# A change to a kernel

A Trainium2 kernel in raw Bass. Each change is traced through the code before it is run; then its result is given, and at the end why.

## The inputs

From the reference program:

~~~python
kernel_name = 'mk_perceiver_d1_seqx_r8_464c55'
~~~

The reference program's inputs, by name, type and shape:

~~~text
x: float32 [2, 32, 512]
ctx_4096: float32 [2, 512, 512]
L0_xattn_W_lin1: float32 [64, 256]
L0_xattn_b_lin1: float32 [64]
L0_xattn_W_lin2: float32 [64, 256]
L0_xattn_b_lin2: float32 [64]
L0_xattn_W_conv1: float32 [32, 64]
L0_xattn_W_conv2: float32 [64, 64]
L0_xattn_W_conv3: float32 [32, 128]
L0_attn_up_w: float32 [128, 512]
L0_attn_gate_w: float32 [128, 512]
L0_attn_local_point: float32 [128]
L0_attn_local_approx_output: float32 [512, 128]
L0_attn_fuse_weight: float32 [512, 128, 6]
L0_attn_discount_factor: float32 [6]
L0_attn_ffn_gate_w: float32 [1248, 512]
L0_attn_ffn_up_w: float32 [1248, 512]
L0_attn_ffn_down_w: float32 [512, 1248]
L0_ffn_weight: float32 [512, 512]
L0_ffn_lora_A: float32 [8, 512, 16]
L0_ffn_lora_B: float32 [8, 16, 512]
L0_ffn_gw1: float32 [32, 512]
L0_ffn_gb1: float32 [32]
L0_ffn_ln_gamma: float32 [32]
L0_ffn_ln_beta: float32 [32]
L0_ffn_gw2: float32 [8, 32]
L0_ffn_gb2: float32 [8]
~~~

## The kernel

This version passes the check below. Parts that the changes do not touch are left out, as marked.

~~~python
import concourse.bass as bass
from concourse import mybir
from contextlib import ExitStack
F32 = mybir.dt.float32
F16 = mybir.dt.float16
BF16 = mybir.dt.bfloat16
I32 = mybir.dt.int32
ALU = mybir.AluOpType
ACT = mybir.ActivationFunctionType
AX = mybir.AxisListType.X
P = 128
B, C, N = 2, 32, 512
K = 10
LEFT = K // 2
M = 4
BITS = 10
NK = N // P
PB = 3
SLOT = 32
BLOCKS = 43
PIECES = 4
PTS = BLOCKS * PB
PTS_LAST = N - (PIECES - 1) * PTS
COLS = BLOCKS * SLOT
NC = BLOCKS * K
STEPS = 2 * B * PIECES
PERMS = ([2, 0, 3, 1], [1, 3, 0, 2])
THIRDS = [(0, 16), (16, 16), (32, 11)]
FSW = LEFT + PIECES * PTS + K
OUT_CH = [C, 2 * C]
QBUF = 5
LINE = list(range(2 * B * PIECES))
# ... lines 33 to 42 stand in the diff
               if max(LINE.index(g) - (2 if g % PIECES else 1), 0 if g < PIECES else FEATURES_AT[g // PIECES - 1]) == t]
              for t in range(LAST_STEP + 1)]
def piece_at(t):
    return LINE[t] if 0 <= t < len(LINE) else None
def pieces_up_to(t):
    return sum(g is not None for g in LINE[:max(t + 1, 0)])
def fresh(t):
    ahead = piece_at(t + 1)
    return t in FEATURES_AT and ahead is not None and ahead == PIECES * (1 + FEATURES_AT.index(t))
def value_chunks(g):
    first = B * PIECES
# ... lines 54 to 62 left out
T = B * C
# ... lines 64 to 66 left out
CONST_WIDTHS = [("own", PB), ("i10", K), ("negblk", P), ("posblk", P), ("eps", 1), ("nhalf", 1), ("point", 32),
                ("digit_w", 16), ("rep", P), ("mean0", P), ("mean1", P), ("ones", P), ("off", PB)]
CONST_AT = {name: (sum(w for _, w in CONST_WIDTHS[:i]), w) for i, (name, w) in enumerate(CONST_WIDTHS)}
CONST_W = sum(w for _, w in CONST_WIDTHS)
def gate_up(banks, j):
    n = FBANKS[j][1]
    if j == 2:
        return banks[6][0:T, 0:n], banks[6][0:T, n:2 * n]
    return banks[2 + 2 * j][0:T, 0:n], banks[3 + 2 * j][0:T, 0:n]
def perceiver_layer(nc, x, coords, consts, ident, wlin, wconv, blin, wc3, upgate, local, fuse, gate, up, ffn2a, ffn2b,
                    moe1, moe2, moe3, rowc, gw2, out):
    ctx = ExitStack()
    with ctx:
        def sb(name, shape, dt=F32):
            return ctx.enter_context(nc.sbuf_tensor(name, shape, dt))
        def sem(name):
            return ctx.enter_context(nc.semaphore(name))
        def view(t, p0, np_, off, dims):
            base = t[p0:p0 + np_, :]
            return bass.AP(base.tensor, base.offset + off, [list(base.ap[0])] + [list(d) for d in dims])
# ... lines 87 to 90 left out
        id_sb = sb("id_sb", [P, P])
# ... lines 92 to 94 left out
        x_sb = sb("x_sb", [C, B, N])
# ... lines 96 to 99 left out
        wc3_sb = sb("wc3_sb", [64, 3, C])
# ... lines 101 to 108 left out
        hs = sb("hs", [P, 2 * PTS * K])
# ... lines 110 to 113 left out
        fs = sb("fs", [P, B * FSW])
        f4 = sb("f4", [P, B * PIECES * PTS])
# ... lines 116 to 124 left out
        hm = sb("hm", [P, 2 * PTS])
# ... lines 126 to 131 left out
        mv = sb("mv", [P, 16])
# ... lines 133 to 135 left out
        ft = [sb("ft0", [C, B, N]), sb("ft1", [C, B, N]), sb("ft2", [2 * C, B, N])]
# ... lines 137 to 152 left out
        lw = [t[:, 0:8 * 256].bitcast(BF16) for t in (vt, hs)]
        def laid_over(t, *shapes):
            at, tiles = 0, []
            for parts, *dims in shapes:
                w = 1
                for d in dims:
                    w *= d
                v = t[0:parts, at:at + w]
                tiles.append(v if len(dims) == 1 else v.rearrange("p (a b) -> p a b", a=dims[0]))
                at += w
            return tiles
        moe1_w = E * R + 32
        fuse_sb, moe2_sb, moe3_sb, moe1_sb = laid_over(oh[:, :].bitcast(F32), (P, (G + 1) * N), (P, NK * N), (P, N),
                                                       (P, NK * moe1_w))
        up_sb, = laid_over(qbd[:, :].bitcast(F32), (P, NK * F))
# ... lines 168 to 175 stand in the diff
        edf = sb("edf", [P, G])
        rst = sb("rst", [T, 16])
        s_ps = ctx.enter_context(nc.psum_tensor("s_ps", [P, 3 * 512], F32))
        v_ps = ctx.enter_context(nc.psum_tensor("v_ps", [P, 2 * 512], F32))
        mt_ps = ctx.enter_context(nc.psum_tensor("mt_ps", [P, 512], F32))
        r_ps = ctx.enter_context(nc.psum_tensor("r_ps", [P, 512], F32))
        z_ps = ctx.enter_context(nc.psum_tensor("z_ps", [P, 512], F32))
        banks = [s_ps[:, 0:512], s_ps[:, 512:1024], s_ps[:, 1024:1536], v_ps[:, 0:512], v_ps[:, 512:1024],
                 mt_ps[:, :], r_ps[:, :], z_ps[:, :]]
        def later_bank_at(i):
            n = LATER_ORDER.index(i)
            return (0, 1, 2, 3, 4, 5)[n] if n < 6 else (3, 4, 5)[n % 3]
        def later_bank(i):
            return banks[later_bank_at(i)]
        ld_first = sem("ld_first")
        ld_const = sem("ld_const")
        ld_graph = sem("ld_graph")
        ld_ffn = sem("ld_ffn")
# ... lines 194 to 199 stand in the diff
        pool_step = sem("pool_step")
        pads_set = sem("pads_set")
        scaled_co = sem("scaled_co")
        co_turned = sem("co_turned")
        digits_ready = sem("digits_ready")
# ... lines 205 to 214 left out
        var_ready = sem("var_ready")
# ... lines 216 to 224 left out
        sorted_ready = sem("sorted_ready")
# ... lines 226 to 236 left out
        sub_ready = sem("sub_ready")
# ... lines 238 to 247 left out
        hs_used = sem("hs_used")
# ... lines 249 to 254 left out
        h3_ready = sem("h3_ready")
        xn_ready = sem("xn_ready")
        xn_turned = sem("xn_turned")
        xnT_ready = sem("xnT_ready")
# ... lines 259 to 286 left out
        def wait_features(eng, g):
            eng.wait_ge(fs_ready, 2 * (g // PIECES + 1))
# ... lines 289 to 292 left out
        def windows_of(eng, g):
            lb, q = divmod(g, PIECES)
            b, first = lb % B, q * PTS
            near = view(fs, 0, P, b * FSW + first, [[PB, BLOCKS], [1, PB], [1, K]])
            mid = view(f4, 0, P, b * PIECES * PTS + first, [[PB, BLOCKS], [1, PB], [0, K]])
            dst = view(qc, 0, P, (g % QBUF) * COLS, [[SLOT, BLOCKS], [K, PB], [1, K]])
            return eng.tensor_tensor(dst, near, mid, ALU.subtract)
        def wait_windows(eng, g):
            lb, q = divmod(g, PIECES)
            if q:
                eng.wait_ge(q_ready, (PIECES - 1) * lb + q)
# ... lines 304 to 306 left out
        def _(sp):
            sp.dma_start(co_sb[:], coords).then_inc(ld_first, 16)
            sp.dma_start(x_sb[:], x).then_inc(ld_first, 16)
            sp.dma_start(id_sb[:], ident).then_inc(ld_first, 16)
            sp.dma_start(cst[:], consts).then_inc(ld_const, 16)
            sp.dma_start(wlin_sb[:], wlin).then_inc(ld_graph, 16)
            sp.dma_start(wconv_sb[:], wconv).then_inc(ld_graph, 16)
            sp.dma_start(blin_sb[:], blin).then_inc(ld_graph, 16)
            sp.dma_start(wc3_sb[:], wc3).then_inc(ld_graph, 16)
            sp.dma_start(upgate_sb[:], upgate).then_inc(ld_ffn, 16)
            sp.dma_start(local_sb[:], local).then_inc(ld_ffn, 16)
            sp.dma_start(gate_sb[:], gate).then_inc(ld_ffn, 16)
            sp.dma_start(rowc_sb[:], rowc).then_inc(ld_ffn, 16)
            sp.dma_start(gw2_sb[:], gw2).then_inc(ld_ffn, 16)
            sp.wait_ge(gathered, 4)
            sp.dma_start(fuse_sb, fuse).then_inc(ld_late, 16)
# ... lines 323 to 328 stand in the diff
            sp.dma_start(ffn2_sb[:, 0:(NF - 1) * N], ffn2a).then_inc(ld_down, 16)
            sp.dma_start(ffn2_sb[0:FCH[-1][1], (NF - 1) * N:NF * N], ffn2b).then_inc(ld_down, 16)
            sp.wait_ge(y_out, 1)
            sp.dma_start(out, xn2).then_inc(stored, 16)
            sp.wait_ge(stored, 16)
        @block.gpsimd
        def _(pool):
            step = [0]
            def link(ins):
                step[0] += 1
                ins.then_inc(pool_step, 1)
                pool.wait_ge(pool_step, step[0])
# ... lines 341 to 347 left out
            pool.memset(fs[:], 0.0).then_inc(pads_set, 1)
            pool.memset(f4[:], 0.0).then_inc(pads_set, 1)
# ... lines 350 to 353 left out
            def rstd(n, col, np_):
                pool.wait_ge(var_ready, n + 1)
                t, w = col
                link(pool.tensor_tensor(t, t, eps_of(np_, w), ALU.add))
                pool.tensor_tensor(t, t, half_of(np_, w), ALU.pow).then_inc(rstd_ready, 1)
# ... lines 359 to 365 left out
            def spread_max(g):
# ... lines 367 to 369 left out
                pool.tensor_tensor(view(md, 0, P, 0, [[K, BLOCKS], [1, K]]),
                                   view(mx, 0, P, 0, [[1, BLOCKS], [0, K]]),
                                   view(cst, 0, P, CONST_AT["i10"][0], [[0, BLOCKS], [1, K]]),
                                   ALU.mult).then_inc(md_ready, 1)
            rstd(0, (mv[0:C, 1:4:2], 2), C)
            pool.wait_ge(keys_ready, 1)
            for i in range(2 * M):
                at = CONST_AT["digit_w"][0] + (i % 2) * B * M + M + i // 2
                pool.tensor_scalar(lw[1][:, i * N:(i + 1) * N], src2, cst[:, at:at + 1], None, ALU.mult)\
                    .then_inc(late_weights_ready, 1)
            windows(1)
# ... lines 381 to 400 stand in the diff
            step = [0]
            def link(ins):
                step[0] += 1
                ins.then_inc(act_step, 1)
                act.wait_ge(act_step, step[0])
# ... lines 406 to 413 left out
            def repeated_features(lb):
                b = lb % B
                act.wait_ge(rep_ready, lb + 1)
                if lb >= 2:
                    act.wait_ge(q_ready, (PIECES - 1) * (lb - 1))
                    act.wait_ge(q_first_ready, lb - 1)
                    act.wait_ge(centre_ready, lb - 1)
                at = b * PIECES * PTS
                act.activation(f4[:, at:at + N], r_ps[:, :], ACT.Copy).then_inc(rep_used, 1)
                link(act.activation(f16h[:], r_ps[:, :], ACT.Copy))
                act.activation(f16f[:, 0:N], f16h[:], ACT.Copy).then_inc(rep_used, 1)
            def sorted_features(lb):
# ... lines 426 to 429 left out
                act.activation(view(gs, 0, P, 0, [[P, NK], [1, M], [M, C]]),
                               view(z_ps, 0, P, 0, [[P, NK], [C, M], [1, C]]), ACT.Copy).then_inc(turned_ready, 1)
                act.wait_ge(sorted_ready, lb + 1)
                at = b * FSW
                act.activation(fs[:, at + LEFT:at + LEFT + N], z_ps[:, :], ACT.Copy).then_inc(fs_ready, 1)
                act.activation(fs[:, at + LEFT + N:at + FSW], view(z_ps, 0, P, N - 1, [[0, FSW - LEFT - N]]),
                               ACT.Copy).then_inc(fs_ready, 1)
            def centre_part(lb):
# ... lines 438 to 442 left out
                act.activation(gc[:, b * 2 * PTS:b * 2 * PTS + w], z_ps[:, 0:w], ACT.Copy).then_inc(gc_ready, 1)
            def front(g, h):
# ... lines 445 to 447 left out
                act.activation(view(qbd, 32 * h, 32, (g % 2) * BLOCKS * P + 32 * h, [[P, BLOCKS], [1, SLOT]]),
                               view(qc, 32 * h, 32, (g % QBUF) * COLS, [[SLOT, BLOCKS], [1, SLOT]]),
                               ACT.Copy).then_inc(bd_act_ready, 1)
            def first_of_three(g):
# ... lines 452 to 455 left out
                act.activation(view(sc, 0, P, (g % 2) * NC, [[K, BLOCKS], [1, K]]),
                               view(s_ps, 0, P, 0, [[SLOT, BLOCKS], [1, K]]), ACT.Copy,
                               scale=cst[:, o:o + 1]).then_inc(part0_ready, 1)
            def exps(g):
                act.wait_ge(sub_ready, g + 1)
# ... lines 461 to 469 left out
            def probabilities(g):
# ... lines 471 to 474 left out
                for j in range(PB):
                    act.activation(view(px, 0, P, (g % 2) * COLS + j * K, [[SLOT, BLOCKS], [1, K]]),
                                   view(pn, 0, P, 0, [[K, BLOCKS], [1, K]]), ACT.Exp,
                                   bias=cst[:, o + j:o + j + 1]).then_inc(spread_ready, 1)
            def evacuate(g, j):
                lb, q = divmod(g, PIECES)
# ... lines 481 to 483 left out
                half = q // side if lb >= B else lb
                if lb >= B and q % side == 0 and j == 0:
                    act.wait_ge(hs_used, 2 * (lb - B) + 1 + half)
                p0 = oc * (q % side)
                act.wait_ge(h_ready, 3 * g + j + 1)
# ... lines 489 to 498 stand in the diff
            repeated_features(0)
            for i in RANKS_LATER[0]:
                count_smaller(8 + i // 2, later_bank(i))
            sorted_features(0)
# ... lines 503 to 508 left out
            for t in range(LAST_STEP + 1):
                ahead, now, last, second, third = (piece_at(t + i) for i in (1, 0, -1, -2, -3))
                feats = 1 + FEATURES_AT.index(t) if t in FEATURES_AT else None
                if last is not None:
                    first_of_three(last)
                if second is not None and not (t - 1 in FEATURES_AT and t - 1 not in TAIL_AT):
# ... lines 515 to 520 left out
                if third is not None:
                    evacuate(third, 0)
                    evacuate(third, 1)
                if second is not None:
                    probabilities(second)
                if ahead is not None and not fresh(t):
                    front(ahead, 0)
                urgent = feats and t in TAIL_AT
                if urgent:
# ... lines 530 to 532 left out
                if last is not None:
                    exps(last)
                if third is not None and not urgent:
                    evacuate(third, 2)
                if ahead is not None and not fresh(t):
                    front(ahead, 1)
                if feats and not urgent:
                    logs(last)
                    repeated_features(feats)
                if urgent:
# ... lines 543 to 551 stand in the diff
                act.wait_ge(gu_ready, j + 1)
                if j >= 1:
                    act.wait_ge(gu_used, j)
                act.activation(sig[:, 0:n], gate_up(banks, j)[0], ACT.Exp, scale=-1.0).then_inc(gu_exp, 1)
            act.wait_ge(top_exp_in, 1)
            act.activation(mo[:, 200:201], mo[:, 199:200], ACT.Exp).then_inc(top_exp, 1)
        @block.vector
        def _(dve):
            step = [0]
            def link(ins):
                step[0] += 1
                ins.then_inc(dve_step, 1)
                dve.wait_ge(dve_step, step[0])
            def mark(ins):
                step[0] += 1
                ins.then_inc(dve_step, 1)
            def settle():
                dve.wait_ge(dve_step, step[0])
            v = dve
            norm = [0]
            def wait_rstd():
                norm[0] += 1
                dve.wait_ge(rstd_ready, norm[0])
            dve.wait_ge(ld_first, 48)
            lo, hi, rng, rc, sca, er = (qs[:, i:i + 1] for i in range(6))
            link(v.tensor_reduce(lo, co_sb[:], AX, ALU.min))
            link(v.tensor_reduce(hi, co_sb[:], AX, ALU.max))
            link(v.tensor_tensor(rng, hi, lo, ALU.subtract))
            link(v.tensor_scalar(rng, rng, 1e-6, None, ALU.add))
            link(v.reciprocal(rc, rng))
            link(v.tensor_scalar(sca, rc, float(2 ** BITS - 1), None, ALU.mult))
            v.tensor_scalar(co_sb[:], co_sb[:], lo, sca, ALU.subtract, ALU.mult).then_inc(scaled_co, 1)
            def ln_stats(src):
                for b in range(B):
                    link(v.bn_stats(bst[0:C, 6 * b:6 * b + 6], src[:, b, :]))
                    v.bn_aggr(mv[0:C, 2 * b:2 * b + 2], bst[0:C, 6 * b:6 * b + 6]).then_inc(
                        var_ready if b == B - 1 else dve_step, 1)
# ... lines 589 to 607 left out
            for c in range(3):
                for o in range(2):
                    d = c if c == 2 else c ^ o
                    src = view(qv, 0, P, 24 + d, [[3, B], [6, NK]])
# ... lines 612 to 635 left out
            X = [kx[:, 32 * (2 - c) + 16:32 * (2 - c) + 32] for c in range(3)]
# ... lines 637 to 643 left out
            at = ma.offset - kt.offset
# ... lines 645 to 661 left out
            for i in range(5):
                ins = v.tensor_copy(view(dg, 0, P, 8 * i, [[1, M], [4, B], [40, NK]]),
# ... lines 664 to 667 left out
            ins.then_inc(digits_ready, 1)
# ... lines 669 to 680 left out
            v.tensor_scalar(src2[0:40, :], src2[0:40, :], 1.0, None, ALU.add).then_inc(keys_ready, 1)
            dve.wait_ge(keys_ready, 1)
            for i in range(2 * M):
                m, part = divmod(i, 2)
                at = CONST_AT["digit_w"][0] + part * B * M + m
# ... lines 686 to 692 left out
            for ins in ln_apply(ft[0], x_sb):
                ins.then_inc(ft_ready, 1)
# ... lines 695 to 705 left out
            def one_hot(b):
# ... lines 707 to 710 left out
                for m in range(M):
                    for k in range(NK):
                        i = (b * M + m) * NK + k
                        at = ((b * NK + k) * M + m) * N
# ... lines 715 to 722 left out
            def split_features(lb):
# ... lines 724 to 726 left out
                split([fpartb[:, i * P:(i + 1) * P] for i in range(3)], [frest[:, i * P:(i + 1) * P] for i in range(2)],
                      z_ps[:, 0:P]).then_inc(parts_ready, 1)
            def split_weights():
                link(split([wparts[:, i * 96:(i + 1) * 96] for i in range(3)],
                           [frest[:, i * P:i * P + 96] for i in range(2)], wnb[:]))
                for half in range(3):
                    for h in range(4):
                        v.tensor_copy(view(wv, 32 * h, 32, half * 3 * P + 32 * h, [[P, 3], [1, 32]]),
                                      view(wparts, 32 * h, 32, 32 * half, [[96, 3], [1, 32]])).then_inc(wv_ready, 1)
            def turn_values(g, third):
# ... lines 737 to 741 left out
                for half in range(halves):
                    c = value_chunks(g) + halves * third + half
                    dve.wait_ge(v_ready, c + 1)
                    at = (g % 2) * 2 * COLS + t0 * oc + half * SLOT
                    v.transpose(view(vt, 0, P, at, [[oc, n], [1, SLOT]]), v_ps[:, (c % 2) * 512:(c % 2) * 512 + n * SLOT])\
                     .then_inc(vt_ready, 1)
            def compact(g):
# ... lines 749 to 753 left out
                for j in (1, 2):
                    link(v.scalar_tensor_tensor(flat, view(s_ps, 0, P, j * K, [[SLOT, BLOCKS], [1, K]]),
                                                cst[:, m0 + j:m0 + j + 1], flat, ALU.mult, ALU.add))
                v.tensor_reduce(mx[:], flat, AX, ALU.max).then_inc(max_ready, 1)
            def subtract(g):
                dve.wait_ge(mt_ready, g + 1)
                own = sc[:, (g % 2) * NC:(g % 2) * NC + NC]
                v.tensor_tensor(own, own, mt_ps[:, 0:NC], ALU.add).then_inc(sub_ready, 1)
            def first_windows(g):
                b = g // PIECES % B
                wait_features(dve, g)
                link(windows_of(v, g))
                for i in range(LEFT):
                    w = LEFT - i
                    at = (g % QBUF) * COLS + (i // PB) * SLOT + (i % PB) * K
                    ins = v.tensor_tensor(view(qc, 0, P, at, [[1, w]]),
                                          view(fs, 0, P, b * FSW + LEFT + i + LEFT, [[0, w]]),
                                          view(f4, 0, P, b * PIECES * PTS + i, [[0, w]]), ALU.subtract)
                    if i < LEFT - 1:
                        mark(ins)
                settle()
                ins.then_inc(q_first_ready, 1)
# ... lines 776 to 782 left out
            def logits(g):
# ... lines 784 to 786 left out
                v.scalar_tensor_tensor(pn[:], sc[:, (g % 2) * NC:(g % 2) * NC + NC], SCALE, lr[:], ALU.mult,
                                       ALU.subtract).then_inc(logit_ready, 1)
            def records(layer, half, width, split_, short):
                last = half == layer
                for i in range(split_):
                    a = half * width + i * width // split_
                    z = half * width + (short if last and i == split_ - 1 else (i + 1) * width // split_)
# ... lines 794 to 803 stand in the diff
                    dve.wait_ge(ft_ready, 2 + lb)
# ... lines 805 to 830 stand in the diff
                    n = 0
                    for half in range(halves):
                        for np_, a, z in records(l, half, PTS, 1, PTS_LAST):
                            mark(v.bn_stats(bsm[0:np_, 18 * j + 6 * n:18 * j + 6 * n + 6], t[0:np_, a:z]))
                            n += 1
                settle()
                mark(v.bn_aggr(mv[:, 10:12], bsm[:, 18:18 + 6 * n]))
                mark(v.bn_aggr(mv[:, 8:10], bsm[:, 0:6 * n]))
                link(v.bn_aggr(mv[:, 0:2], bst[:, 0:6 * (3 * halves + 1)]))
# ... lines 840 to 848 stand in the diff
                dve.wait_ge(stat_mean, 2 * lb + 1)
                link(v.tensor_copy(mv[:, 4:5], mt_ps[:, 440:441]))
                link(v.tensor_tensor(mv[:, 5:6], mv[:, 10:11], mv[:, 4:5], ALU.subtract))
                v.scalar_tensor_tensor(mv[:, 2:3], mv[:, 5:6], mv[:, 5:6], mv[:, 1:2], ALU.mult, ALU.add)\
                 .then_inc(stat_in, 1)
            def tail_variance(lb):
                dve.wait_ge(stat_mean, 2 * lb + 2)
                v.tensor_copy(mv[:, 3:4], mt_ps[:, 440:441]).then_inc(var_ready, 1)
                link(v.tensor_tensor(mv[:, 4:5], mv[:, 4:5], bv_sb[:, lb // B:lb // B + 1], ALU.add))
            def tail_norm(lb):
                l, b = divmod(lb, B)
                w = (1 + l) * PTS
                wait_rstd()
                link(v.tensor_scalar(hn[:, 0:w], hm[:, 0:w], mv[:, 4:5], mv[:, 3:4], ALU.subtract, ALU.mult))
                oc = OUT_CH[l]
                for q in range(PIECES):
                    p0 = 32 * q if l == 0 else 64 * (q % 2)
                    o = 0 if l == 0 else (q // 2) * PTS
                    n = PTS if q < PIECES - 1 else PTS_LAST
                    src = hn[p0:p0 + oc, o:o + n]
                    ins = v.scalar_tensor_tensor(ft[l + 1][:, b, q * PTS:q * PTS + n], src, 0.2, src,
                                                 ALU.mult, ALU.max)
                    if q < PIECES - 1:
                        mark(ins)
                settle()
                ins.then_inc(ft_ready, 1)
# ... lines 875 to 881 left out
            for i in RANKS_LATER[2]:
                if i % 2:
                    count_below(16 + i, later_bank(i))
            front(0, 2)
# ... lines 886 to 907 stand in the diff
                if t in TAIL_AT[:B]:
                    tail(lb)
                    logits(second)
                    tail_mean(lb)
                    turn_values(second, 0)
                    tail_variance(lb)
                    turn_values(second, 1)
                    tail_norm(lb)
                    split_features(1 + FEATURES_AT.index(t))
                    compact(last)
                    turn_values(second, 2)
                    subtract(last)
                else:
                    if last is not None:
                        compact(last)
# ... lines 923 to 929 stand in the diff
                        turn_values(second, 2)
                for g in WINDOWS_AT[t]:
                    if g % PIECES == 0:
                        first_windows(g)
                if ahead is not None and not fresh(t):
                    front(ahead, 2)
                    front(ahead, 3)
# ... lines 937 to 944 stand in the diff
                    tail_norm(lb)
                if t == FEATURES_AT[0] - 1:
                    one_hot(1)
# ... lines 948 to 956 stand in the diff
            up, delta, power, keep, tmp = col[0], col[1], col[2], col[3], col[4:4 + G]
            link(v.tensor_copy(up, banks[0][:, 0:T]))
            link(v.tensor_scalar(delta, banks[1][:, 0:T], local_sb[:, 0:1], None, ALU.subtract))
            link(v.scalar_tensor_tensor(keep, delta, -2.5, up, ALU.is_ge, ALU.mult))
            link(v.scalar_tensor_tensor(keep, delta, 2.5, keep, ALU.is_le, ALU.mult))
            link(v.tensor_copy(power, delta))
            for m in range(G):
                if m:
                    link(v.tensor_tensor(power, power, delta, ALU.mult))
                ins = v.scalar_tensor_tensor(tmp[m], power, edf[:, m:m + 1], up if m < 4 else keep,
                                             ALU.mult, ALU.mult)
                if m < G - 1:
                    link(ins)
            ins.then_inc(tmp_ready, 1)
            def act_turned(j):
# ... lines 972 to 975 left out
                v.tensor_copy(actT[:, c0:c0 + whole, :], view(banks[j % 2], 0, P, 0, [[T, whole], [1, T]]))\
                 .then_inc(actT_ready, 1)
                if whole < nb:
                    w = n - whole * P
                    v.tensor_copy(actT[0:w, c0 + whole, :], banks[j % 2][0:w, whole * T:nb * T]).then_inc(actT_ready, 1)
            for j, (f0, n, _) in enumerate(FBANKS):
                gate_ps, up_ps = gate_up(banks, j)
                dve.wait_ge(gu_exp, j + 1)
                s_ = sig[:, 0:n]
                link(v.tensor_scalar(s_, s_, 1.0, None, ALU.add))
                link(v.reciprocal(s_, s_))
                link(v.tensor_tensor(s_, gate_ps, s_, ALU.mult))
                v.tensor_tensor(act_rows[:, f0:f0 + n], up_ps, s_, ALU.mult).then_inc(gu_used, 1)
                if j >= 1:
# ... lines 990 to 996 stand in the diff
            v.tensor_scalar(xn2, x2, rst[:, 0:1], rst[:, 1:2], ALU.subtract, ALU.mult).then_inc(xn2_ready, 1)
            dve.wait_ge(xn2_turned, 1)
            v.tensor_copy(xnT, view(v_ps, 0, P, 0, [[T, NK], [1, T]])).then_inc(xn2T_ready, 1)
            dve.wait_ge(moe_h, 1)
            h = mo[:, 0:32]
            g_b1, gam, bet, g_b2, rev = (rowc_sb[:, a:a + w] for a, w in ((0, 32), (32, 32), (64, 32), (96, E), (96 + E, E)))
            link(v.tensor_tensor(h, banks[0][0:T, E * R:E * R + 32], g_b1, ALU.add))
            link(v.bn_stats(rst[:, 4:10], h))
            v.bn_aggr(rst[:, 2:4], rst[:, 4:10]).then_inc(var_ready, 1)
            wait_rstd()
            link(v.tensor_scalar(h, h, rst[:, 2:3], rst[:, 3:4], ALU.subtract, ALU.mult))
            link(v.tensor_tensor(h, h, gam, ALU.mult))
            link(v.tensor_tensor(h, h, bet, ALU.add))
            v.tensor_scalar(h, h, 0.0, None, ALU.max).then_inc(moe_relu, 1)
            dve.wait_ge(moe_relu_turned, 1)
            v.tensor_copy(hT, banks[1][0:32, 0:T]).then_inc(moe_hT, 1)
# ... lines 1013 to 1015 left out
            link(v.tensor_tensor(gt, banks[2][0:T, 0:E], g_b2, ALU.add))
# ... lines 1017 to 1019 left out
            for k in range(2):
                link(v.tensor_scalar(eq, gt, top[:, k:k + 1], None, ALU.is_equal))
                if k == 1:
                    link(v.tensor_tensor(eq, eq, free, ALU.mult))
                link(v.tensor_tensor(pk, eq, rev, ALU.mult))
                link(v.tensor_reduce(mo[:, 80 + k:81 + k], pk, AX, ALU.max))
                link(v.tensor_scalar(one[:, 8 * k:8 * k + 8], rev, mo[:, 80 + k:81 + k], None, ALU.is_equal))
                if k == 0:
                    link(v.tensor_scalar(free, one[:, 0:8], -1.0, 1.0, ALU.mult, ALU.add))
            v.tensor_copy(mo[:, 110:126], one).then_inc(picks_ready, 1)
            v.tensor_tensor(mo[:, 199:200], top[:, 1:2], top[:, 0:1], ALU.subtract).then_inc(top_exp_in, 1)
            dve.wait_ge(top_exp, 1)
            link(v.tensor_scalar(mo[:, 201:202], mo[:, 200:201], 1.0, None, ALU.add))
# ... lines 1033 to 1041 left out
            v.tensor_tensor(view(mo, 0, T, 256, [[R, E], [1, R]]), view(s_ps, 0, T, 0, [[R, E], [1, R]]),
                            view(mo, 0, T, 130, [[1, E], [0, R]]), ALU.mult).then_inc(lora_ready, 1)
            dve.wait_ge(lora_turned, 1)
            v.tensor_copy(tT, banks[1][:, 128:128 + T]).then_inc(lora_T, 1)
            dve.wait_ge(moe_out, 1)
            v.tensor_tensor(xn2, z_ps[0:T, :], x2, ALU.add).then_inc(y_out, 1)
        @block.tensor
        def _(pe):
            mm = pe.matmul
# ... lines 1051 to 1068 left out
            def differences(b, m, k, bank):
                pe.wait_ge((weights_ready, late_weights_ready)[b], 2 * m + 2)
                for part in range(2):
                    at = (2 * m + part) * N + k * P
                    last = mm(bank, lw[b][:, at:at + P], rhs2[:], start=part == 0, stop=part == 1)
                return last
            for i in range(16):
# ... lines 1076 to 1080 left out
                differences(0, *divmod(i, NK), banks[i % 8]).then_inc(diff_d_ready if i % 2 else diff_a_ready, 1)
# ... lines 1082 to 1094 left out
            def repeat_features(lb):
# ... lines 1096 to 1100 left out
                mm(r_ps[:, :], const("rep")[0:C, :], ft[l][:, b, :], start=True, stop=True).then_inc(rep_ready, 1)
# ... lines 1102 to 1117 left out
            def sort_features(lb):
# ... lines 1119 to 1121 left out
                last.then_inc(sorted_ready, 1)
# ... lines 1123 to 1145 left out
            def row_max(g):
                pe.wait_ge(md_ready, g + 1)
                if g >= 1:
                    pe.wait_ge(sub_ready, g)
                mm(mt_ps[:, 0:NC], negones, md[:], start=True, stop=True).then_inc(mt_ready, 1)
            def row_sum(g):
# ... lines 1152 to 1154 left out
                at = LINE.index(g) + 1
                made = sum(t_ < at or at == t_ in TAIL_AT for t_ in FEATURES_AT)
                pe.wait_ge(rep_used, 2 * (1 + made))
                mm(r_ps[:, 0:NC], posones, ex[:], start=True, stop=True).then_inc(sum_ready, 1)
            def project(g, i):
                halves = 1 + g // (B * PIECES)
                j, half = divmod(i, halves)
# ... lines 1162 to 1167 left out
                variant = 0 if halves == 1 else 1 + half
                for part in range(3):
                    w = (variant * 3 + part) * P
                    o = (g % QBUF) * COLS + t0 * SLOT
                    last = mm(v_ps[:, (c % 2) * 512:(c % 2) * 512 + n * SLOT], wv[:, w:w + P],
                              qc[:, o:o + n * SLOT], start=part == 0, stop=part == 2)
                last.then_inc(v_ready, 1)
            def attend(g, j):
                lb, q = divmod(g, PIECES)
# ... lines 1177 to 1180 left out
                at = LINE.index(g) + 3
                if j == 0:
                    pe.wait_ge(spread_ready, 3 * (g + 1))
                    pe.wait_ge(vt_ready, value_chunks(g + 1))
                    pe.wait_ge(gc_ready, 1 + sum(t_ + (t_ == FEATURES_AT[0]) < at for t_ in FEATURES_AT))
                    if at - 1 == FEATURES_AT[0]:
# ... lines 1187 to 1190 left out
                for t in range(n):
                    w = vt[:, (g % 2) * 2 * COLS + (t0 + t) * oc:(g % 2) * 2 * COLS + (t0 + t + 1) * oc]
                    a = (g % 2) * COLS + (t0 + t) * SLOT
                    last = mm(z_ps[p0:p0 + oc, t * PB * K:(t + 1) * PB * K], w, px[:, a:a + PB * K],
                              start=True, stop=True)
                last.then_inc(h_ready, 1)
            def conv3(b, parts):
# ... lines 1198 to 1214 stand in the diff
                    .then_inc(stat_mean, 1)
            def later_differences(part):
                for i in RANKS_LATER[part]:
                    n = LATER_ORDER.index(i)
                    before = [j for j in LATER_ORDER[:n] if later_bank_at(j) == later_bank_at(i)]
                    if before:
                        same = [j for j in LATER_ORDER[:LATER_ORDER.index(before[-1]) + 1] if j % 2 == before[-1] % 2]
# ... lines 1222 to 1232 left out
            for t in range(LAST_STEP + 1):
                now, last, second, third = (piece_at(t - i) for i in range(4))
                feats = 1 + FEATURES_AT.index(t) if t in FEATURES_AT else None
                def values(j):
                    if second is not None:
                        halves = 1 + second // (B * PIECES)
                        for i in range(halves * j, halves * j + halves):
                            project(second, i)
                def outputs(j):
                    if third is not None:
                        attend(third, j)
                tail = TAIL_AT.index(t) if t in TAIL_AT else None
                urgent = feats and tail is not None
# ... lines 1246 to 1248 left out
                values(0)
                outputs(1)
                if urgent:
                    average(tail, 0)
                values(1)
                if urgent:
                    average(tail, 1)
                    outputs(2)
                    values(2)
                    turn_features(feats)
                    repeat_features(feats)
                    gather(feats)
                    row_max(last)
                    sort_features(feats)
# ... lines 1263 to 1270 stand in the diff
                    pe.wait_ge(counted_a, 16)
                if now is not None:
                    scores(now)
                if now == 0:
                    later_differences(3)
                    pe.wait_ge(counted_d, 16)
                if feats and not urgent:
                    turn_features(feats)
                    repeat_features(feats)
                    gather(feats)
                if urgent:
# ... lines 1282 to 1302 stand in the diff
                    last = mm(banks[j][:, 0:T], upgate_sb[:, k, j * S:(j + 1) * S], xnT[:, k, :],
                              start=k == 0, stop=k == NK - 1)
            last.then_inc(gp_ready, 1)
            def hidden(j):
                f0, n, _ = FBANKS[j]
                for which, bank in enumerate(gate_up(banks, j)):
                    for k in range(NK):
                        w = up_sb[:, k * F + f0:k * F + f0 + n] if which else gate_sb[:, k, f0:f0 + n]
                        last = mm(bank, xnT[:, k, :], w, start=k == 0, stop=k == NK - 1)
                last.then_inc(gu_ready, 1)
            def turn_hidden(j):
# ... lines 1314 to 1318 left out
                for i in range((n + P - 1) // P):
                    w = min(P, n - i * P)
                    last = pe.transpose(banks[j % 2][0:w, i * T:(i + 1) * T], act_rows[:, f0 + i * P:f0 + i * P + w],
                                        id_sb[0:T, 0:T])
                last.then_inc(act_in, 1)
            def down(j):
                _, n, c0 = FBANKS[j]
                pe.wait_ge(actT_ready, j + 1 if j < 2 else 4)
                for i in range(c0, c0 + (n + P - 1) // P):
                    w = FCH[i][1]
                    last = mm(z_ps[0:T, :], actT[0:w, i, :], ffn2_sb[0:w, i * N:(i + 1) * N],
# ... lines 1330 to 1360 left out
            pe.transpose(banks[1][0:32, 0:T], mo[:, 0:32], id_sb[0:T, 0:T]).then_inc(moe_relu_turned, 1)
            pe.wait_ge(moe_hT, 1)
            mm(banks[2][0:T, 0:E], hT, gw2_sb[:], start=True, stop=True).then_inc(moe_gates, 1)
# ... lines 1364 to 1369 left out
            pe.transpose(banks[1][:, 128:128 + T], mo[:, 256:256 + P], id_sb[0:T, 0:T]).then_inc(lora_turned, 1)
            pe.wait_ge(lora_T, 1)
            mm(z_ps[0:T, :], tT, moe3_sb, start=False, stop=True).then_inc(moe_out, 1)
# ... lines 1373 to 1408 left out
def kernel(**inputs):
# ... lines 1410 to 1415 left out
    def rows(v):
        return np.broadcast_to(v, (T, v.shape[0]))
# ... lines 1418 to 1458 left out
~~~

## The check

Each version is built for the chip and then run in the instruction-level simulator with its race detector on. The run must end, and the outputs must be finite and agree with the reference within bounds. A version can fail by a data race, a semaphore race, a deadlock, NaN or inf, wrong values, a read of memory that it has not written, or a refusal by the build. The simulator fills memory that was never written with NaN and refuses most reads of bytes that still belong to an earlier tile.

## Change 1, to the kernel above

~~~diff
--- before.py
+++ after.py
@@ -33,10 +33,9 @@
 RANKS_LATER = [[0, 2, 4, 6, 8, 10], [1, 3, 5], [7, 12, 9, 14], [11, 13, 15]]
 LATER_ORDER = sum(RANKS_LATER, [])
 TAIL_AT = [LINE.index(PIECES * i + PIECES - 1) + 4 for i in range(2 * B)]
-TAIL_AT[B] += 1
-HALF_AT = [LINE.index(PIECES * i + 1) + 4 for i in range(B, 2 * B)]
-CONV3_AT = LINE.index(2 * B * PIECES - 1) + 1
-ROWS_AT = CONV3_AT + 2
+TAIL_AT[B] += 2
+HALF_AT = {LINE.index(PIECES * B + 2 * half + 1) + 4: (B, half) for half in range(2)}
+HALF_AT[TAIL_AT[B] + 1] = (2 * B - 1, 0)
 FEATURES_AT = [2] + TAIL_AT[:B]
 LAST_STEP = TAIL_AT[-1]
 WINDOWS_AT = [[g for g in range(2, STEPS)
@@ -168,8 +167,8 @@
         ffn2_sb, = laid_over(vt, (P, NF * N))
         act_rows, sig, hT, tT = laid_over(hs, (T, F), (T, 512), (32, T), (P, T))
         x2, xn2, mo, gp = laid_over(px, (T, N), (T, N), (T, N), (P, 12 * T))
-        x1, = laid_over(f4, (C, B, N))
-        h3, = laid_over(fs, (C, B, N))
+        x1, = laid_over(f4, (T, N))
+        h3, = laid_over(fs, (T, N))
         xr, = laid_over(gs, (T, N))
         xnT, = laid_over(f16h[:, :].bitcast(F32), (P, NK, T))
         actT, = laid_over(qc[:, :].bitcast(F32), (P, NF, T))
@@ -194,6 +193,7 @@
         ld_late = sem("ld_late")
         ld_down = sem("ld_down")
         ld_up = sem("ld_up")
+        ld_x_rows = sem("ld_x_rows")
         stored = sem("stored")
         dve_step = sem("dve_step")
         act_step = sem("act_step")
@@ -323,6 +323,9 @@
             sp.dma_start(moe1_sb, moe1).then_inc(ld_late, 16)
             sp.dma_start(moe2_sb, moe2).then_inc(ld_late, 16)
             sp.dma_start(moe3_sb, moe3).then_inc(ld_late, 16)
+            sp.wait_ge(sorted_ready, 2 * B)
+            for b in range(B):
+                sp.dma_start(xr[b * C:b * C + C, :], x[:, b, :]).then_inc(ld_x_rows, 16)
             sp.wait_ge(s_ready, STEPS)
             sp.dma_start(up_sb, up).then_inc(ld_up, 16)
             sp.wait_ge(h_ready, 3 * STEPS)
@@ -381,20 +384,15 @@
             for t in range(LAST_STEP + 1):
                 if piece_at(t - 1) is not None and t not in TAIL_AT[:B]:
                     spread_max(piece_at(t - 1))
-                if t == ROWS_AT:
-                    for i in range(2):
-                        rstd(4 + i, (mv[0:C, 13:14], 1), C)
                 if t in TAIL_AT:
-                    rstd(6 if t == LAST_STEP else 1 + TAIL_AT.index(t), (mv[:, 3:4], 1), P)
+                    rstd(1 + TAIL_AT.index(t), (mv[:, 3:4], 1), P)
                 if t in TAIL_AT[:B]:
                     spread_max(piece_at(t - 1))
                 for g in WINDOWS_AT[t]:
                     if g % PIECES:
                         windows(g)
-            for i in range(2):
-                rstd(7 + i, (mv[0:C, 15:16], 1), C)
-            rstd(9, (rst[:, 1:2], 1), T)
-            rstd(10, (rst[:, 3:4], 1), T)
+            for i, col in enumerate((11, 13, 1, 3)):
+                rstd(5 + i, (rst[:, col:col + 1], 1), T)
         @block.scalar
         def _(act):
             nc.scalar.preload_act_table_set("natural_log_exp_and_others")
@@ -489,10 +487,6 @@
                 o = half * PTS * K + t0 * PB * K
                 act.activation(hs[p0:p0 + oc, o:o + n * PB * K], z_ps[p0:p0 + oc, 0:n * PB * K], ACT.Copy)\
                    .then_inc(hs_ready, 1)
-            def rows_turned(b):
-                act.wait_ge(xn_turned, b + 1)
-                act.activation(xnT[:, :, b * C:b * C + C], view(banks[2], 0, P, b * C, [[T, NK], [1, C]]), ACT.Copy)\
-                   .then_inc(xnT_ready, 1)
             for i in range(8):
                 count_smaller(i, banks[2 * i % 8])
             act.wait_ge(pads_set, 11)
@@ -543,9 +537,8 @@
                     centre_part(feats)
                 elif t - 1 == FEATURES_AT[0]:
                     centre_part(1)
-                if t == ROWS_AT:
-                    rows_turned(0)
-            rows_turned(1)
+            act.wait_ge(xn_turned, 1)
+            act.activation(xnT, view(banks[2], 0, P, 0, [[T, NK], [1, T]]), ACT.Copy).then_inc(xnT_ready, 1)
             act.wait_ge(ld_ffn, 80)
             act.activation(edf[:], local_sb[:, 1:1 + G], ACT.Exp, scale=-1.0).then_inc(edf_ready, 1)
             for j, (_, n, _) in enumerate(FBANKS):
@@ -794,10 +787,6 @@
                     yield P, a, z
                 if last:
                     yield P - OUT_CH[layer], half * width + short, (half + 1) * width
-            def half_maxima(lb, half):
-                at = (half if lb >= B else lb) * PTS * K
-                return v.tensor_reduce(hm[:, half * PTS:half * PTS + PTS], view(hs, 0, P, at, [[K, PTS], [1, K]]),
-                                       AX, ALU.max)
             def tail_half(lb, half):
                 l = lb // B
                 if half == 0:
@@ -805,26 +794,25 @@
                 dve.wait_ge(hs_ready, 3 * PIECES * (lb + 1) - (6 if half < l else 0))
                 at = (half if l else lb) * PTS * K
                 pts = slice(half * PTS, half * PTS + PTS)
-                if half < l:
-                    mark(half_maxima(lb, half))
+                mark(v.tensor_reduce(hm[:, pts], view(hs, 0, P, at, [[K, PTS], [1, K]]), AX, ALU.max))
                 mark(v.tensor_reduce(hb[:, pts], view(hs, 0, P, at, [[K, PTS], [1, K]]), AX, ALU.add))
                 shift = at - half * PTS * K
                 for i, (np_, a, z) in enumerate(records(l, half, PTS * K, 3, PTS_LAST * K)):
                     n = 3 * half + i
                     ins = v.bn_stats(bst[0:np_, 6 * n:6 * n + 6], hs[0:np_, shift + a:shift + z])
-                    if half < l and i == 2:
-                        ins.then_inc(hs_used, 1)
-                        dve.wait_ge(hs_used, 2 * (lb - B) + 3)
-                    else:
+                    if i < 2 + (half == l):
                         mark(ins)
+                settle()
+                ins.then_inc(hs_used, 1)
+                dve.wait_ge(hs_used, lb + 1 if l == 0 else 2 * (lb - B) + 3 + half)
             def tail(lb):
                 l, b = divmod(lb, B)
                 halves = 1 + l
                 w = halves * PTS
                 dve.wait_ge(gc_ready, lb + 1)
                 centre = gc[:, b * 2 * PTS:b * 2 * PTS + w]
-                tail_half(lb, l)
-                settle()
+                if (lb, l) not in HALF_AT.values():
+                    tail_half(lb, l)
                 link(v.tensor_scalar(hb[:, 0:w], hb[:, 0:w], 1.0 / K, None, ALU.mult))
                 link(v.tensor_tensor(hu[:, 0:w], hb[:, 0:w], centre, ALU.add))
                 for j, t in enumerate((hb, hu)):
@@ -840,9 +828,6 @@
                 v.tensor_copy(mv[:, 2:3], mv[:, 10:11]).then_inc(stat_in, 1)
                 link(v.tensor_tensor(mv[:, 1:2], mv[:, 1:2], mv[:, 9:10], ALU.subtract))
                 mark(v.tensor_tensor(mv[:, 1:2], mv[:, 1:2], mv[:, 11:12], ALU.add))
-                half_maxima(lb, l).then_inc(hs_used, 1)
-                settle()
-                dve.wait_ge(hs_used, lb + 1 if l == 0 else 2 * (lb - B) + 4)
                 link(v.tensor_tensor(hm[:, 0:w], hm[:, 0:w], centre, ALU.add))
                 v.tensor_scalar(hm[:, 0:w], hm[:, 0:w], bv_sb[:, l:l + 1], None, ALU.add).then_inc(gc_used, 1)
             def tail_mean(lb):
@@ -886,22 +871,6 @@
             front(0, 3)
             for i in RANKS_LATER[3]:
                 count_below(16 + i, later_bank(i))
-            def row_stats(src, at):
-                link(v.bn_stats(rst[0:C, 4:10], src))
-                v.bn_aggr(mv[0:C, at:at + 2], rst[0:C, 4:10]).then_inc(var_ready, 1)
-            def rows(b):
-                dve.wait_ge(h3_ready, b + 1)
-                h, x_, at = h3[:, b, :], x1[:, b, :], 12 + 2 * b
-                mean, root = mv[0:C, at:at + 1], mv[0:C, at + 1:at + 2]
-                row_stats(banks[b][0:C, :], at)
-                wait_rstd()
-                link(v.tensor_scalar(h, banks[b][0:C, :], mean, root, ALU.subtract, ALU.mult))
-                link(v.scalar_tensor_tensor(h, h, 0.2, h, ALU.mult, ALU.max))
-                link(v.tensor_tensor(x_, x_sb[:, b, :], h, ALU.add))
-                row_stats(x_, at)
-                mark(v.tensor_copy(xr[C * b:C * b + C, :], x_))
-                wait_rstd()
-                v.tensor_scalar(h, x_, mean, root, ALU.subtract, ALU.mult).then_inc(xn_ready, 1)
             for t in range(LAST_STEP + 1):
                 ahead, last, second = (piece_at(t + i) for i in (1, -1, -2))
                 lb = TAIL_AT.index(t) if t in TAIL_AT else None
@@ -923,7 +892,11 @@
                     if second is not None:
                         logits(second)
                         turn_values(second, 0)
+                        if lb == B:
+                            tail(lb)
                         turn_values(second, 1)
+                        if lb == B:
+                            tail_mean(lb)
                     if last is not None:
                         subtract(last)
                     if second is not None:
@@ -937,8 +910,11 @@
                 if t in FEATURES_AT and lb is None:
                     split_features(1 + FEATURES_AT.index(t))
                 if t in HALF_AT:
-                    tail_half(B + HALF_AT.index(t), 0)
-                if lb is not None and t not in TAIL_AT[:B]:
+                    tail_half(*HALF_AT[t])
+                if lb == B:
+                    tail_variance(lb)
+                    tail_norm(lb)
+                if lb == 2 * B - 1:
                     tail(lb)
                     tail_mean(lb)
                     tail_variance(lb)
@@ -948,9 +924,20 @@
                 if fresh(t):
                     front(ahead, 2)
                     front(ahead, 3)
-                if t == ROWS_AT:
-                    rows(0)
-            rows(1)
+            def row_stats(src, at):
+                link(v.bn_stats(rst[:, 4:10], src))
+                v.bn_aggr(rst[:, at:at + 2], rst[:, 4:10]).then_inc(var_ready, 1)
+            dve.wait_ge(h3_ready, 1)
+            h3_ps = banks[0][0:T, :]
+            row_stats(h3_ps, 10)
+            wait_rstd()
+            link(v.tensor_scalar(h3, h3_ps, rst[:, 10:11], rst[:, 11:12], ALU.subtract, ALU.mult))
+            link(v.scalar_tensor_tensor(h3, h3, 0.2, h3, ALU.mult, ALU.max))
+            dve.wait_ge(ld_x_rows, 32)
+            link(v.tensor_tensor(x1, xr, h3, ALU.add))
+            row_stats(x1, 12)
+            wait_rstd()
+            v.tensor_scalar(h3, x1, rst[:, 12:13], rst[:, 13:14], ALU.subtract, ALU.mult).then_inc(xn_ready, 1)
             dve.wait_ge(gp_ready, 1)
             dve.wait_ge(edf_ready, 1)
             col = [gp[:, i * T:(i + 1) * T] for i in range(12)]
@@ -990,7 +977,7 @@
                     act_turned(j - 1)
             act_turned(2)
             dve.wait_ge(y_ready, 1)
-            link(v.tensor_tensor(x2, z_ps[0:T, :], xr, ALU.add))
+            link(v.tensor_tensor(x2, z_ps[0:T, :], x1, ALU.add))
             link(v.bn_stats(rst[:, 4:10], x2))
             v.bn_aggr(rst[:, 0:2], rst[:, 4:10]).then_inc(var_ready, 1)
             wait_rstd()
@@ -1198,17 +1185,8 @@
                 pe.wait_ge(ft_ready, 5 + (2 in parts and b))
                 for j in parts:
                     kk = 64 if j == 2 else 32
-                    last = mm(banks[b][0:C, :], wc3_sb[0:kk, j, :], ft[j][0:kk, b, :], start=j == 0, stop=j == 2)
-                if 2 in parts:
-                    last.then_inc(h3_ready, 1)
-            def turn_rows(b):
-                pe.wait_ge(xn_ready, b + 1)
-                if b:
-                    pe.wait_ge(xnT_ready, 1)
-                for k in range(NK):
-                    last = pe.transpose(banks[2][:, k * T + b * C:k * T + b * C + C], h3[:, b, k * P:(k + 1) * P],
-                                        id_sb[0:C, 0:C])
-                last.then_inc(xn_turned, 1)
+                    last = mm(banks[0][b * C:b * C + C, :], wc3_sb[0:kk, j, :], ft[j][0:kk, b, :], start=j == 0, stop=j == 2)
+                return last
             def average(lb, r):
                 pe.wait_ge(stat_in, 2 * lb + r + 1)
                 mm(mt_ps[:, 440:441], const(f"mean{lb // B}"), mv[:, 2:3], start=True, stop=True)\
@@ -1263,8 +1241,12 @@
                 else:
                     if last is not None:
                         row_max(last)
+                    if tail == B:
+                        average(tail, 0)
                     outputs(2)
                     values(2)
+                    if tail == B:
+                        average(tail, 1)
                 if last is not None:
                     row_sum(last)
                 if now == 0:
@@ -1282,21 +1264,19 @@
                     centre(feats)
                 elif t - 1 == FEATURES_AT[0]:
                     centre(1)
-                if tail is not None and not urgent:
-                    if last is not None:
-                        pe.wait_ge(sub_ready, last + 1)
+                if tail == 2 * B - 1:
                     average(tail, 0)
                     average(tail, 1)
-                if t == CONV3_AT:
+                if t == LAST_STEP - 1:
                     pe.wait_ge(max_ready, STEPS)
-                if t == CONV3_AT + 1:
                     conv3(0, [0, 1, 2])
-                if t == ROWS_AT:
                     conv3(1, [0, 1])
-                    turn_rows(0)
-            conv3(1, [2])
-            turn_rows(1)
-            pe.wait_ge(xnT_ready, 2)
+            conv3(1, [2]).then_inc(h3_ready, 1)
+            pe.wait_ge(xn_ready, 1)
+            for k in range(NK):
+                last = pe.transpose(banks[2][:, k * T:(k + 1) * T], h3[:, k * P:(k + 1) * P], id_sb[0:T, 0:T])
+            last.then_inc(xn_turned, 1)
+            pe.wait_ge(xnT_ready, 1)
             pe.wait_ge(ld_ffn, 80)
             for j in range(2):
                 for k in range(NK):
~~~

### Trace

1. The diff in order, with B=2, PIECES=4, STEPS=16, T=64.
 - Schedule: `TAIL_AT` becomes [7, 11, 17, 19]. `HALF_AT` becomes {13:(2,0), 15:(2,1), 18:(3,0)}. `CONV3_AT` and `ROWS_AT` go. `LAST_STEP` is 19.
 - Overlays: `x1` on `f4` and `h3` on `fs`, both [64, 512].
 - New semaphore `ld_x_rows`, and two SP DMAs into `xr` (over `gs`).
 - Pool: `rstd` numbering becomes 0, 1..4, 5..8.
 - Act: a single `xnT` copy from bank 2, so `xnT_ready` reaches 1.
 - DVE `tail_half` and `tail`: maxima move into `tail_half`, and `hs_used` moves to its last `bn_stats`.
 - DVE loop: tail 2 is interleaved at t=17. The per-batch rows become one 64-row block, and `x2` adds `x1`.
 - PE: `conv3` goes to bank 0 at partitions 0 and 32, with a 64-row transpose and moved averages.

2. `hs_used` count. Is each increment matched? DVE increments once per `tail_half`: (0,0)→1 at t=7, (1,0)→2 at t=11, (2,0)→3 at t=13, (2,1)→4 at t=15, (3,0)→5 at t=18, (3,1)→6 at t=19. The DVE waits are `lb + 1` = 1, 2 and `2 * (lb - B) + 3 + half` = 3, 4, 5, 6, which agree. Act waits `2 * (lb - B) + 1 + half`: pieces 8, 10, 12, 14 want 1, 2, 3, 4. Piece 12 overwrites half 0 after (2,0), and piece 14 overwrites half 1 after (2,1). The counts are exact.

3. Does the `hs_used` increment release `hs` before the two reduces have read it? It sits on the last `bn_stats`, issued after both reduces and the other records. The Trainium skill calls VectorE's queue strict FIFO, and the same engine's earlier operations precede that `bn_stats`. The removed half<l branch incremented at the same point, after the same reads. For half==l there are four records, so `i < 2 + (half == l)` marks 0..2 and leaves record 3. For half<l there are three, with 0 and 1 marked. `ins` is the unmarked one each time, so it carries only one increment. `settle()` covers the marked results and the `hs_used` wait covers the last, so later readers of `hb`, `hm` and `bst` are ordered.

4. Are the `hs_ready` waits reachable? (2,0) wants 30, pieces 0..9, and piece 9 is evacuated at Act t=12. (2,1) wants 36, reached at t=14. (3,0) wants 42, reached at t=16. (3,1) wants 48, piece 15 at t=18. `ft_ready` at half 0 wants 2+lb: (3,0) wants 5, which `tail_norm(2)` gives at t=17, before t=18. So half 0 of `hm`/`hb` is not overwritten while tail 2 still needs it.

5. Is `tail_half(2,1)` run exactly once? `if (lb, l) not in HALF_AT.values()`: (2,1) is present, so `tail(2)` skips it. (3,1), (0,0) and (1,0) are absent, so they run inside `tail`. Records n=0..6 of `bst` are complete before `bn_aggr(... 0:42)`, and nothing printed rewrites `bst` at t=16.

6. Possible cycle at t=17. There second=15, last is None, third=14. DVE: logits(15), turn 0, tail(2), turn 1, tail_mean(2), turn 2, variance, norm. PE: outputs 0, values 0, outputs 1, values 1, `average(2,0)`, outputs 2, values 2, `average(2,1)`.
 - Turn 1 needs values(1), which PE issues before its wait for stat_in ≥5. DVE's tail(2) gives the 5, and needs only `gc_ready` 3 and earlier evacuations.
 - `tail_mean` needs stat_mean 5, from `average(2,0)`.
 - Turn 2 needs values(2). Those need v_ps halves freed by turn 1, already past, and outputs(2) of piece 14. Its Act evacuations need hs_used 4, given at t=15.
 - `average(2,1)` wants stat_in 6, from `tail_mean`. Variance wants stat_mean 6.
 No cycle.

7. The wait `sub_ready, last + 1` before the averages is gone. Can `mt_ps[:, 440:441]` be written while DVE still reads the bank? `subtract(15)` runs on DVE at t=16, before tail(2)'s stat_in increment at t=17 on the same in-order queue. At t=19 the preceding DVE read is `tail_variance(2)` at t=17, before stat_in 7. For tails 0 and 1 the urgent path is unchanged. PE's row_max(15) is earlier in PE order. The bank is free.

8. `var_ready`/`rstd_ready`: initial 1, tails 2..5, then four more: h3, x1, x2, gating h. Pool's `rstd(5 + i)` waits 6, 7, 8, 9 on columns 11, 13, 1, 3. DVE writes aggregates at 10:12, 12:14, 0:2, 2:4, whose variance columns are 11, 13, 1, 3. Stats use 4:10, so there is no overlap, and all fit in `rst` [64,16]. Pool runs rstd(3) at t=17 with no earlier blocking work.

9. PE at t=18: `conv3(0,[0,1,2])` and `conv3(1,[0,1])` want ft_ready 5. The expression `2 in parts and b` gives 0 or False. After the loop, `conv3(1,[2])` wants 6, from tail_norm(3). `max_ready` 16 covers compact(15). The first DVE wait on `h3_ready` comes after DVE finishes t=19, so nothing DVE owes depends on PE's final part except the averages, which precede it.

10. Bank 0 now holds two groups. Does a start clear another's bits? conv3(0) writes partitions 0..31, conv3(1) writes 32..63. The Trainium skill's PSUM page gives the zero region as bank × written quadrant. Group 0 is also finished before group 1 starts. The group left open across t=19 sees only averages in the `mt_ps` bank. Output 512 fp32 is one bank, and partition 32 is a legal column tile. Matmuls complete in program order, so one `h3_ready` on the final matmul covers both batches.

11. `xr` DMA: `sorted_ready, 2 * B` = 4 follows the last `sort_features(3)`, t=11. Act filled `gs` before that matmul, and no printed line writes `gs` later. `x` fills `x_sb` [C, B, N], so `x[:, b, :]` is [32, 512]. `xr[b * C:b * C + C, :]` covers 0..63. The wait is `ld_x_rows, 32`, the full total of both DMAs, so no partial count is relied on. SP's next wait, `s_ready` 16, comes later, so the queue is not held up harmfully.

12. `x1` and `h3` now cover 64 partitions. `fs` and `f4` have 1062 and 1032 columns, so 512 fit. Who may still read them? The windows on DVE are earlier in its order, and DVE's own later waits cover them. Pool's windows precede rstd(5), whose `rstd_ready` DVE waits for before the first write to `h3` and later `x1`. `x1` must live until `x2`: of the printed overlays none else uses `f4`. Lines 137 to 152 are hidden, so another alias cannot be excluded but none is shown.

13. Row shapes: transpose input h3[:, 128 columns] is [64,128], identity [64,64], output [128,64] in bank 2 at k·64. Act's view `[[T, NK], [1, T]]` matches `xnT` [128,4,64]. PE waits xnT_ready 1, matching the single increment. Writing bank 0 by the next matmuls follows DVE's read of it through xn_ready. Writing bank 2 in `hidden(0)` follows Act's read. `hm` + `centre` at t=17 uses gc of b=0, whose next writer does not exist.

14. Weighing: no count, bank or order fault was found. The riskiest new access is the DMA into `xr` over `gs`, closed by `sp.wait_ge(sorted_ready, 2 * B)` and `dve.wait_ge(ld_x_rows, 32)`. Next is Act reusing `hs` on the earlier `hs_used`, closed by its position on the last reader. Residual risk lies in hidden lines that may alias `f4` or name removed constants. The forecast is a pass.

Verdict before the run: it passes the check (chance of passing: 84 in 100).

### Result

The version passed the check.

## Why change 1 passed

A near version deadlocked:

~~~text
DeadlockException: Deadlock detected!
simulate(): machine quiescent with 55 timeline(s) still parked — deadlock:
  core 0 I-1854: parked on SemWait { wait: SyncWait { sync_type: semaphore, id: 128, ant_name: Some("ft_ready"), wait_mode: sem_ge_imm, wait_value: Some(5), wait_reg: None }, receive_overhead_ns: 11 }
  core 0 I-215: parked on SemWait { wait: SyncWait { sync_type: semaphore, id: 126, ant_name: Some("var_ready"), wait_mode: sem_ge_imm, wait_value: Some(4), wait_reg: None }, receive_overhead_ns: 35 }
[cut]
~~~

From that version to this one:

~~~diff
--- before.py
+++ after.py
@@ -35,6 +35,6 @@
 TAIL_AT = [LINE.index(PIECES * i + PIECES - 1) + 4 for i in range(2 * B)]
 TAIL_AT[B] += 2
-HALF_AT = {LINE.index(PIECES * i + 2 * half + 1) + 4: (i, half) for i in range(B, 2 * B) for half in range(2)
-           if (i, half) != (2 * B - 1, 1)}
+HALF_AT = {LINE.index(PIECES * B + 2 * half + 1) + 4: (B, half) for half in range(2)}
+HALF_AT[TAIL_AT[B] + 1] = (2 * B - 1, 0)
 FEATURES_AT = [2] + TAIL_AT[:B]
 LAST_STEP = TAIL_AT[-1]
~~~

The easiest place to break is where `tail_half(3, 0)` runs. At half 0 DVE executes `dve.wait_ge(ft_ready, 2 + lb)`, here 5, and only `tail_norm(2)`, on the same in-order DVE queue, brings `ft_ready` to 5. `TAIL_AT[B]` is 17. In that step the loop runs `tail_half(*HALF_AT[t])` before `tail_variance(lb)` and `tail_norm(lb)`. This version sets `HALF_AT[TAIL_AT[B] + 1] = (2 * B - 1, 0)`, so the call falls at t=18, after the increment.

The near version's comprehension gave 13:(2,0), 15:(2,1) and `LINE.index(13) + 4` = 17:(3,0). DVE then parked on `ft_ready` 5 before it reached the increment. That matches I-1854. The message names no engine, and PE's `conv3` also waits for 5, so the DVE match is likely, not proven. I-215, `var_ready` 4, fits Pool's `rstd(1 + 2)`, which waits for the increment in `tail_variance(2)`, likewise behind the parked wait.

The rule comes from the code: a wait must not precede, on its own queue, the only instruction able to satisfy it. The wait also keeps `hm` and `hb` half 0 from being overwritten before tail 2 is done.

On a chip. No chip run of this version is shown, and a pass in the simulator leaves that open.

The trace in hindsight. The forecast was right. Step 4 decided it: `(3,0) wants 5, which tail_norm(2) gives at t=17, before t=18`, the ordering the near version lacked. Step 8's count for `rstd(3)`, waiting on `var_ready` 4, agrees with the message. Step 14 ranks the `xr` DMA as riskiest, although the near failure lay in the schedule.

Step 12 rested on left-out lines for other aliases of `f4`; step 11 spoke only of printed writes to `gs`. The pass settles, in the simulator only, those alias doubts and the doubt about removed constants.

To carry over. When a change moves an entry in a step schedule, check within its new step that each wait the moved call makes is satisfied by an instruction issued earlier on that queue or by another engine, since its only producer may stand later in the same step.
